# Graph neural network layer with edge messages, node sums and normalisation

A Trainium2 kernel in raw Bass, and a series of changes to it. Each change is traced through the code, then its result is given.

The edges are taken in groups of eight 128-edge tiles, and each group uses one of the twelve slots of `edge_in`. For a group, the Pool engine gathers rows of `x` by source index and the scalar engine places the edge attributes. The vector engine makes the one-hot destinations; the tensor engine transposes the tiles, runs both layers and sums the messages, and the vector engine adds the sums into a window of `sums`. Bodies of 24 groups are looped, and beside them lots of finished nodes are updated, normalised and stored. The order between engines comes only from semaphore counts, such as `s_xg` for gathered rows and `s_in_T` for transposed slots, and a second branch handles edge orders that do not fit the windows.

## The inputs

The reference program's inputs, by name, type and shape:

~~~text
x: float32 [12500, 64]
src: int32 [400000]
dst: int32 [400000]
edge_attr_16: float32 [400000, 16]
L0_gnn_W1: float32 [144, 64]
L0_gnn_b1: float32 [64]
L0_gnn_W2: float32 [64, 64]
L0_gnn_b2: float32 [64]
L0_gnn_W3: float32 [128, 64]
L0_gnn_b3: float32 [64]
~~~

## The kernel

This version passes the check below. Parts that the changes do not touch are left out, as marked.

~~~python
import concourse.bass as bass
import concourse.mybir as mybir
from contextlib import ExitStack
def gnn_layer(nc, x, src, dst, edge_attr, W1, b1, W2, b2, W3, b3, out):
    F32, I32, F32R = mybir.dt.float32, mybir.dt.int32, mybir.dt.float32r
    ALU, ACT, AX = mybir.AluOpType, mybir.ActivationFunctionType, mybir.AxisListType
    P = 128
    N, H = x.shape
    E, D = edge_attr.shape
    T = 8
    HT = T // 2
    G = P * T
    FULL = E // G
    TT = (E - FULL * G) // P
    assert 0 < TT < T and E == FULL * G + TT * P and 2 * H == P and T * D == P
    NG = FULL + 1
    WIN = P - H - D
    LASTW = N - WIN
    IOTA = slice(WIN, 2 * WIN)
    OH, XS, EA = slice(0, WIN), slice(WIN, WIN + H), slice(WIN + H, P)
    NT = -(-N // P)
    NPAD = NT * P
    N0 = (NT - 1) * P
    NREM = N - N0
    EPS = 1e-5
    C = HT * P
    B = 24
    BODIES = FULL // B
    S = 12
    CH = 8
    RING = 3
    NW = 6
    LEAD = 3
    CHUNKS = FULL // CH
    assert B % S == 0 and B == CH * RING and B % NW == 0 and FULL - CHUNKS * CH < CH - 1 and FULL > BODIES * B
    LT = B * G * N // (E * P)
    LN = LT * P
    PER_GROUP = LN // B
    LOTS = BODIES - 1
    LAST_T = NT - LOTS * LT
    SETTLED = 4
    LOT_READ, LOT_SUM, LOT_ZC, LOT_SILU, LOT_MEAN, LOT_SQ, LOT_STD, LOT_NORM, LOT_STORE = 8, 9, 10, 11, 12, 13, 14, 15, 17
    assert LN % B == 0 and LAST_T == T and LT < T and SETTLED <= LOT_READ
    QF = FULL // P
    QR = FULL - QF * P
    Q = QF + 1
    PER_BODY = 12
    PICKED = T - 1
    PARTS = 2
    HB = C // H
    ROUNDS = 2
    PLACES = ROUNDS * HB
    SETS = -(-NT // PLACES)
    PLACE_MASK = P * (PLACES - 1)
    PIECES = [(r, c) for r in range(ROUNDS) for c in range(SETS) if c * PLACES + r * HB < NT]
    NP = len(PIECES)
    assert P * PLACES * (1 << (SETS - 1).bit_length()) > NPAD and PER_BODY % 2 == 0
    AFTER_SUMS, AFTER_SECOND, AFTER_FIRST = range(3)
    SPOTS = 3 * B
    def spot(piece):
        return piece * SPOTS // (PER_BODY * NP)
    KEY_MASK = sum(P * PLACES << i for i in range((SETS - 1).bit_length())) + P - 1
    BEGUN = [spot(i * NP) for i in range(PER_BODY)]
    HALF = [spot(i * NP + sum(r == 0 for r, _ in PIECES) - 1) for i in range(PER_BODY)]
    ENDED = [spot(i * NP + NP - 1) for i in range(PER_BODY)]
    KEYED = [min(h + 1, e) for h, e in zip(HALF, ENDED)]
    TARGET = [e // 3 + 3 for e in ENDED]
    assert len(set(t % B for t in TARGET)) == PER_BODY and max(TARGET) < B + S
    FIRST_PICK, BODY_OF = min(TARGET), {t % B: i for i, t in enumerate(TARGET)}
    def picked(g):
        i = BODY_OF.get(g % B)
        return i is not None and 0 <= (g - TARGET[i]) // B < BODIES
    def tiles_of(g):
        return TT if g == FULL else T - picked(g)
    def rows_landed(k, v):
        def upto(g):
            return sum(tiles_of(h) for h in range(g % S, g + 1, S))
        if isinstance(k, int):
            return 16 * upto(k * B + v)
        each = upto(2 * B + v) - upto(B + v)
        assert all(upto(q * B + v) == upto(B + v) + (q - 1) * each for q in range(1, BODIES) if q * B + v < FULL)
        return k * (16 * each) + 16 * (upto(B + v) - each)
    ctx = ExitStack()
    with ctx:
        def sb(name, shape, dt=F32):
            return ctx.enter_context(nc.sbuf_tensor(name, shape, dt))
        def pb(name, banks=()):
            return ctx.enter_context(nc.psum_tensor(name, [P, *banks, C], F32))
        def sem(name):
            return ctx.enter_context(nc.semaphore(name))
        node_d = nc.dram_tensor("node_terms", [NPAD, 2 * H], F32, kind="Internal").ap()
        sums = sb("sums", [P, NPAD])
        parts = sb("parts", [P, PARTS, NT, H], F32R)
        edge_in = sb("edge_in", [P, S, T, P])
        src_i = sb("src_i", [P, RING, CH, T], I32)
        dst_i = sb("dst_i", [P, RING, CH, T], I32)
        ea = sb("ea", [P, RING, CH, T * D])
        dst_g = sums[:, 0:Q * G].bitcast(I32).rearrange("p (q e) -> p q e", e=G)
        xs = sums[:, Q * G:Q * G + NT * H].rearrange("p (k f) -> p k f", f=H)
        at_first, at_last = (sums[:, Q * G + NT * H + i * G:Q * G + NT * H + (i + 1) * G] for i in range(2))
        assert (Q + 2) * G + NT * H <= NPAD
        ident = sb("ident", [P, P])
        iota = sb("iota", [P, P])
# ... lines 104 to 167 left out
        s_flag = sem("general_known")
        s_split = sem("split_step")
        s_xT = sem("x_transposed")
        s_xTc = sem("x_T_copied")
        s_node = sem("node_terms_done")
        s_nodec = sem("node_terms_copied")
        s_noded = [sem("node_terms_stored0"), sem("node_terms_stored1")]
        s_clear = sem("sums_cleared")
        s_src = [sem(f"src_loaded{q}") for q in range(RING)]
        s_dst = [sem(f"dst_loaded{q}") for q in range(RING)]
        s_ea = [sem(f"ea_loaded{q}") for q in range(RING)]
        s_tail = sem("tail_src_loaded")
        s_tail_dst = sem("tail_dst_loaded")
        s_tail_ea = sem("tail_ea_loaded")
        s_win = [sem(f"window_loaded{w}") for w in range(NW)]
        s_xg = [sem(f"x_gathered{s}") for s in range(S)]
        s_eac = sem("ea_placed")
        s_rel = sem("dst_rel_made")
        s_oh = sem("onehot_made")
        s_in_T = sem("edge_in_transposed")
        s_in_c = sem("edge_in_copied")
        s_z1 = sem("z1_done")
        s_h = sem("h_done")
        s_z2 = sem("z2_done")
        s_biased = sem("z2_biased")
        s_msg = sem("messages_done")
        s_cut = sem("tail_cut")
        s_every = sem("tiles_summed")
        s_masked = sem("messages_masked")
        s_other = sem("second_node_summed")
        s_pair = sem("pair_made")
# ... lines 199 to 233 left out
        ANY = 2
        SRC, DST = 0, 1
        REST = CHUNKS * CH
# ... lines 237 to 249 left out
        BANKS = [(k, min(k + HT, NT)) for k in range(0, NT, HT)]
# ... lines 251 to 253 left out
        def row(w):
            return w.rearrange("(a n) -> a n", a=1)
        def column(w):
            return w.rearrange("(n a) -> n a", a=1)
        msg_all = msg[:, :, :, :].rearrange("p c a f -> p (c a f)")
        def done(k, v):
            return k * B + (v + 1)
        def ring(v):
            return v // CH % RING, v % CH
        def loaded(k, v):
            return k * 16 + 16 * (v // B + 1)
        @block.sync
        def _(sp):
            def load_chunk(c, q):
                sp.dma_start(src_i[:, q, :, :], src_c[c]).then_inc(s_src[q], 16)
                sp.dma_start(dst_i[:, q, :, :], dst_c[c]).then_inc(s_dst[q], 16)
                sp.dma_start(ea[:, q, :, :], ea_c[c]).then_inc(s_ea[q], 16)
            def load_rest(q):
                many = FULL - REST
                sp.dma_start(src_i[:, q, 0:many, :], src_r).then_inc(s_src[q], 16)
                sp.dma_start(dst_i[:, q, 0:many, :], dst_r).then_inc(s_dst[q], 16)
                sp.dma_start(ea[:, q, 0:many, :], ea_r).then_inc(s_ea[q], 16)
                sp.dma_start(src_i[:, q, many, 0:TT], src_t).then_inc(s_tail, 16)
                sp.dma_start(dst_i[:, q, many, 0:TT], dst_t).then_inc(s_tail_dst, 16)
                sp.dma_start(dst_i[:, q, many, TT:T], no_node[:, TT:T]).then_inc(s_tail_dst, 16)
                sp.dma_start(ea[:, q, many, 0:TT * D], ea_t).then_inc(s_tail_ea, 16)
            sp.dma_start(src_i[:, 0, :, :], src_c[0]).then_inc(s_src[0], 16)
            sp.dma_start(dst_g[:, 0:QF, :],
                         dst[0:QF * P * G].rearrange("(q p e) -> p q e", p=P, e=G)).then_inc(s_dst_g, 16)
            sp.wait_ge(s_zeroed, 1)
            sp.dma_start(dst_g[0:QR, QF, :],
                         dst[QF * P * G:FULL * G].rearrange("(p e) -> p e", e=G)).then_inc(s_dst_g, 16)
            sp.dma_start(dst_g[QR:QR + 1, QF, 0:TT * P], row(dst[FULL * G:E])).then_inc(s_dst_g, 16)
            sp.dma_start(dst_g[QR:QR + 1, QF, TT * P:G],
                         row(dst[FULL * G:FULL * G + G - TT * P])).then_inc(s_dst_g, 16)
            sp.dma_start(tail_dst[:, :], dst_t).then_inc(s_dst_g, 16)
            sp.dma_start(xs[:, 0:NT - 1, :],
                         x[0:N0, :].rearrange("(k p) f -> p k f", p=P)).then_inc(s_x, 16)
            sp.dma_start(xs[0:NREM, NT - 1, :], x[N0:N, :]).then_inc(s_x, 16)
            sp.dma_start(src_i[:, 1, :, :], src_c[1]).then_inc(s_src[1], 16)
            sp.dma_start(dst_i[:, 0, :, :], dst_c[0]).then_inc(s_dst[0], 16)
            sp.dma_start(ea[:, 0, :, :], ea_c[0]).then_inc(s_ea[0], 16)
# ... lines 296 to 305 left out
            def load_window(g, w):
                at = sp.value_load(base_i[0:1, bass.ds(g, 1)], min_val=0, max_val=LASTW)
                sp.dma_start(w_in[OH, w, :], node_d[bass.ds(at, WIN), 0:H]).then_inc(s_win[w], 16)
            def load_lot(n, b):
                sp.wait_ge(lots.out, n * 16 + 16)
                sp.dma_start(y[:, 0:LT, :], x[bass.ds(b * LN, LN), :].rearrange("(k p) f -> p k f", p=P)).then_inc(lots.x, 16)
                sp.dma_start(term[:, 0:LT, :],
                             node_d[bass.ds(b * LN, LN), H:2 * H].rearrange("(k p) f -> p k f", p=P)).then_inc(lots.term, 16)
            def store_lot(n, b):
                sp.wait_ge(lots.norm, n + 1)
                sp.dma_start(out[bass.ds(b * LN, LN), :].rearrange("(k p) f -> p k f", p=P), y[:, 0:LT, :]).then_inc(lots.out, 16)
            def body(k, with_lot=True, last=False):
                for u in range(B):
                    if with_lot and u == 0:
# ... lines 320 to 329 left out
            def redo(first):
                with sp.Fori(0, LOTS) as b:
                    load_lot(b + first, b)
                    store_lot(b + first, b)
                sp.wait_ge(lots.out, 16 * (first + LOTS + 1))
            for n in range(2):
                sp.wait_ge(s_noded[n], 16 * len(BANKS[n::2]))
            with sp.If(general == 0):
                for g in range(NW):
# ... lines 339 to 350 left out
            with sp.Else():
# ... lines 352 to 356 left out
                def load_any(g):
                    sp.dma_start(src_i[:, 0, 0, :], src_v[g]).then_inc(a_load, 16)
                    sp.dma_start(dst_i[:, 0, 0, :], dst_v[g]).then_inc(a_load, 16)
                    sp.dma_start(ea[:, 0, 0, :], ea_v[g]).then_inc(a_load, 16)
                load_any(0)
                with sp.Fori(1, FULL) as g:
                    sp.wait_ge(a_added, g * NT)
                    sp.nop(nofuse=True)
                    load_any(g)
                sp.wait_ge(a_added, FULL * NT)
                sp.dma_start(src_i[:, 0, 0, 0:TT], src_t).then_inc(a_load, 16)
                sp.dma_start(dst_i[:, 0, 0, 0:TT], dst_t).then_inc(a_load, 16)
                sp.dma_start(ea[:, 0, 0, 0:TT * D], ea_t).then_inc(a_load, 16)
                sp.wait_ge(s_sums, 1)
                redo(0)
# ... lines 372 to 378 left out
            sp.wait_ge(final.out, 32)
        @block.gpsimd
        def _(pool):
            nc.gpsimd.memset(ident[:], 0.0).then_inc(s_ident, 1)
            pool.wait_ge(s_ident, 1)
            nc.gpsimd.affine_select(out=ident[:], in_=ident[:], compare_op=ALU.not_equal, fill=1.0, base=0,
                                    pattern=[[-1, P]], channel_multiplier=1).then_inc(s_ident, 1)
            nc.gpsimd.iota(iota[:], pattern=[[1, P]], base=0, channel_multiplier=0,
                           allow_small_or_imprecise_dtypes=True).then_inc(s_const, 1)
            nc.gpsimd.iota(early[:], pattern=[[P * PER_GROUP, Q]], base=-PER_GROUP * SETTLED, channel_multiplier=PER_GROUP,
                           allow_small_or_imprecise_dtypes=True).then_inc(s_const, 1)
            nc.gpsimd.iota(key_of[:], pattern=[[P * PLACES, SETS]], base=0, channel_multiplier=1,
                           allow_small_or_imprecise_dtypes=True).then_inc(s_const, 1)
            nc.gpsimd.iota(place_of[:], pattern=[[P, PLACES]], base=0, channel_multiplier=0,
                           allow_small_or_imprecise_dtypes=True).then_inc(s_const, 1)
            def gather(indices, to_slot, tiles, arrived):
                for t in range(tiles):
                    pool.indirect_dma_start(
                        out=edge_in[:, to_slot, t, XS], out_offset=None, in_=x[:, :],
                        in_offset=bass.IndirectOffsetOnAxis(ap=indices[:, t:t + 1], axis=0),
                    ).then_inc(arrived, 16)
            def fill(k, v, tiles):
                q, column_of = ring(v)
                if column_of == 0:
                    pool.wait_ge(s_src[q], loaded(k, v))
                    pool.nop(nofuse=True)
                gather(src_i[:, q, column_of, :], v % S, tiles, s_xg[v % S])
            for g in range(S):
                fill(0, g, tiles_of(g))
            pool.wait_ge(s_flag, 1)
            general = pool.value_load(flags_i[0:1, 0:1], min_val=0, max_val=1)
            with pool.If(general == 0):
                def refill(k, v, tiles):
                    pool.wait_ge(s_in_T, done(k, v - S))
                    pool.nop(nofuse=True)
                    fill(k, v, tiles)
                turns = (FULL - S) // B
                with pool.Fori(0, turns) as k:
                    for v in range(S, S + B):
                        refill(k, v, T - ((v % B) in BODY_OF))
                for g in range(S + turns * B, FULL):
                    refill(0, g, tiles_of(g))
                pool.wait_ge(s_in_T, FULL - S + 1)
                pool.wait_ge(s_tail, 16)
                gather(src_i[:, ring(FULL)[0], FULL % CH, :], FULL % S, TT, s_xg[FULL % S])
            with pool.Else():
                def gather_both(tiles):
                    gather(src_i[:, 0, 0, :], SRC, tiles, a_gath[SRC])
                    gather(dst_i[:, 0, 0, :], DST, tiles, a_gath[DST])
                with pool.Fori(0, FULL) as g:
                    pool.wait_ge(a_load, g * 48 + 48)
                    pool.nop(nofuse=True)
                    gather_both(T)
                pool.wait_ge(a_load, FULL * 48 + 48)
                gather_both(TT)
        @block.scalar
        def _(act):
            act.wait_ge(s_zeroed, 2)
            loads = [(w_in[XS, w, :], W1[0:H, :]) for w in range(NW)]
            loads += [(w_in[EA, w, :], W1[2 * H:2 * H + D, :]) for w in range(NW)]
# ... lines 439 to 443 left out
            loads += [(b2_rep[:, :], row(b2).to_broadcast([P, H])), (b_node[:, 1, :], row(b3).to_broadcast([P, H]))]
            assert len(loads) == n_weights
            for to, of in loads:
                act.dma_start(to, of).then_inc(s_w, 16)
            nc.scalar.activation(tables[:, :], zero_col[:, :], ACT.Silu, bias=zero_col[:, :])
            for n, (a, b) in enumerate(BANKS):
                act.wait_ge(s_xT, n + 1)
                if n >= 2:
                    act.wait_ge(s_node, n - 1)
                nc.scalar.copy(in_T[:, n % 2, 0:(b - a) * H], in_ps[:, n % 2, 0:(b - a) * H]).then_inc(s_xTc, 1)
            act.wait_ge(s_split, 2 * len(BANKS))
            nc.scalar.copy(sums[:, NPAD // 2:NPAD], zero_col[:, :].to_broadcast([P, NPAD - NPAD // 2])).then_inc(s_clear, 1)
            def place_ea(k, v, tail=False):
                q, column_of = ring(v)
                act.wait_ge(s_ea[q], loaded(k, v))
                if tail:
                    act.wait_ge(s_tail_ea, 16)
                nc.scalar.copy(edge_in[:, v % S, :, EA],
                               ea[:, q, column_of, :].rearrange("p (t d) -> p t d", d=D)).then_inc(s_eac, 1)
            def copy_inputs(k, v):
                act.wait_ge(s_in_T, done(k, v))
                nc.scalar.copy(in_T[:, :, :], in_ps[:, :, :]).then_inc(s_in_c, 1)
            def first_silu(k, v):
                act.wait_ge(s_z1, done(k, v))
                nc.scalar.activation(h_T[:, :], z1_ps[:, :], ACT.Silu, bias=b1_col[:, :]).then_inc(s_h, 1)
            def second_silu(k, v):
                act.wait_ge(s_biased, done(k, v))
                nc.scalar.activation(z2_ps[:, :], z2_ps[:, :], ACT.Silu, bias=zero_col[:, :]).then_inc(s_msg, 1)
            act.wait_ge(s_flag, 1)
            general = act.value_load(flags_i[0:1, 0:1], min_val=0, max_val=1)
            late = act.value_load(flags_i[1:2, 0:1], min_val=0, max_val=1)
            def read_lot(n, b):
                nc.scalar.copy(lot_T[:, :], sums[:, bass.ds(b * LN, LN)]).then_inc(lots.read, 1)
            def update(of, n, m):
                act.wait_ge(of.summed, n + 1)
                nc.scalar.activation(term[:, 0:m, :], term[:, 0:m, :], ACT.Silu, bias=zero_col[:, :]).then_inc(of.upd, 1)
            def deviation(of, n, m):
                act.wait_ge(of.var, n + 1)
                nc.scalar.activation(rstd[:, 0:m], var[:, 0:m], ACT.Sqrt).then_inc(of.std, 1)
                nc.scalar.activation(tables[:, :], zero_col[:, :], ACT.Silu, bias=zero_col[:, :])
            def step(k, u, with_lot=False):
                copy_inputs(k, u + 1)
                if not (isinstance(k, int) and k * B + u + LEAD > FULL):
                    place_ea(k, u + LEAD, tail=isinstance(k, int) and k * B + u + LEAD == FULL)
                second_silu(k, u)
                if with_lot and u == LOT_READ:
                    act.wait_ge(s_added, k * B + SETTLED)
                    read_lot(k - 1, k - 1)
                if with_lot and u == LOT_SILU:
                    update(lots, k - 1, LT)
                if with_lot and u == LOT_STD:
                    deviation(lots, k - 1, LT)
                first_silu(k, u + 1)
            def redo(first):
                with act.Fori(0, LOTS) as b:
                    act.wait_ge(s_sums, 1)
                    read_lot(b + first, b)
                    update(lots, b + first, LT)
                    deviation(lots, b + first, LT)
            with act.If(general == 0):
                for g in range(LEAD):
                    place_ea(0, g)
                copy_inputs(0, 0)
                first_silu(0, 0)
                for u in range(B):
                    step(0, u)
                with act.Fori(1, BODIES) as k:
                    for u in range(B):
                        step(k, u, with_lot=True)
                for u in range(FULL - BODIES * B):
                    step(BODIES, u)
                second_silu(0, FULL)
                with act.If(late == 1):
                    redo(LOTS)
            with act.Else():
                def any_group(g, loaded_to, tiles):
                    act.wait_ge(a_load, loaded_to)
                    nc.scalar.copy(edge_in[:, SRC, 0:tiles, EA],
                                   ea[:, 0, 0, 0:tiles * D].rearrange("p (t d) -> p t d", d=D)).then_inc(a_eac, 1)
                    act.wait_ge(a_z1, g + 1)
                    nc.scalar.activation(h_T[:, :], z1_ps[:, :], ACT.Silu, bias=b1_col[:, :]).then_inc(a_h, 1)
                    act.wait_ge(a_biased, g + 1)
                    nc.scalar.activation(msg_all, msg_all, ACT.Silu, bias=zero_col[:, :]).then_inc(a_msg, 1)
                act.wait_ge(a_clear, 1)
                with act.Fori(0, FULL) as g:
                    any_group(g, g * 48 + 48, T)
                any_group(FULL, FULL * 48 + 48, TT)
                redo(0)
            update(final, 0, LAST_T)
            deviation(final, 0, LAST_T)
        @block.vector
        def _(dve):
            steps = [0]
            def step_of(ins):
                ins.then_inc(s_chk, 1)
                steps[0] += 1
                dve.wait_ge(s_chk, steps[0])
# ... lines 541 to 569 left out
            def at_ends(dst_of, first, last, n, out_of):
                for to, of in ((first, 0), (last, n - 1)):
                    ins = nc.vector.tensor_tensor(to, dst_of, dst_of[:, :, of:of + 1].to_broadcast(dst_of.shape), ALU.is_equal)
                step_of(ins)
                step_of(nc.vector.tensor_tensor(first, first, last, ALU.max))
                return nc.vector.tensor_reduce(out_of, first, AX.XY, ALU.min)
# ... lines 576 to 587 left out
            step_of(nc.vector.tensor_copy(base_i[:, :], z1_ps[0:1, 0:Q * P]))
            nc.vector.tensor_scalar(flags_i[:, :], outside_all[:, :], 0.0, None, ALU.is_gt).then_inc(s_flag, 1)
            dve.wait_ge(s_x, 16 * 2)
            dve.wait_ge(s_w, 16 * n_weights)
            for n, (a, b) in enumerate(BANKS):
                first, second = (parts[:, i, a:b, :] for i in range(PARTS))
                nc.vector.tensor_copy(first, xs[:, a:b, :]).then_inc(s_split, 1)
                dve.wait_ge(s_split, n * 2 + 1)
                nc.vector.tensor_sub(second, xs[:, a:b, :], first).then_inc(s_split, 1)
                dve.wait_ge(s_node, n + 1)
                if n >= 2:
                    dve.wait_ge(s_noded[n % 2], 16 * (n // 2))
                nc.vector.tensor_add(staged[n % 2][:, 0:(b - a) * P].rearrange("p (k c) -> p k c", c=P),
                                     pick_ps[n % 2][:, 0:(b - a) * P].rearrange("p (k c) -> p k c", c=P),
                                     b_node[:, :, :].rearrange("p a f -> p (a f)").unsqueeze(1).to_broadcast([P, b - a, P])
                                     ).then_inc(s_nodec, 1)
            dve.wait_ge(s_split, 2 * len(BANKS))
            nc.vector.memset(sums[:, 0:NPAD // 2], 0.0).then_inc(s_clear, 1)
            def window_start(g):
                return dve.value_load(base_i[0:1, bass.ds(g, 1)], min_val=0, max_val=LASTW)
# ... lines 608 to 619 left out
            def bias_z2():
                return nc.vector.tensor_add(msg[:, :, :, :].rearrange("p c a f -> p (c a) f"),
                                            z2_ps[:, :].rearrange("p (k f) -> p k f", f=H),
                                            b2_rep[:, :].unsqueeze(1).to_broadcast([P, T, H]))
            def add_bias(k, v):
                dve.wait_ge(s_z2, done(k, v))
                z2 = z2_ps[:, :].rearrange("p (k f) -> p k f", f=H)
                nc.vector.tensor_add(z2, z2, b2_rep[:, :].unsqueeze(1).to_broadcast([P, T, H])).then_inc(s_biased, 1)
            def pair_messages(k, v, tail=False):
# ... lines 629 to 645 left out
                dve.wait_ge(s_other, done(k, v))
                nc.vector.tensor_sub(pair[:, v % 2, 0, :], every[:, :], pair[:, v % 2, 1, :]).then_inc(s_pair, 1)
            def add_messages(k, v):
                at = window_start(k * B + v)
                dve.wait_ge(s_agg, done(k, v))
                window = sums[:, bass.ds(at, WIN)]
                nc.vector.tensor_add(window, window, agg_ps[:, OH]).then_inc(s_added, 1)
            def find_rows(k, i):
# ... lines 654 to 657 left out
                of = src_i[:, q, column_of, PICKED:PICKED + 1]
                nc.vector.tensor_scalar(find_i[:, 0:1], of, KEY_MASK, None, ALU.bitwise_and).then_inc(s_find, 1)
                nc.vector.tensor_scalar(find_i[:, 1:2], of, PLACE_MASK, None, ALU.bitwise_and).then_inc(s_find, 1)
                dve.wait_ge(s_find, n * 3 + 2)
                nc.vector.tensor_copy(find[:, :], find_i[:, :]).then_inc(s_find, 1)
                dve.wait_ge(s_find, n * 3 + 3)
                nc.vector.tensor_scalar(key_diag[:, :], ident[:, :], find[:, 0:1], None, ALU.mult).then_inc(s_diag, 1)
                for r in range(ROUNDS):
                    nc.vector.tensor_tensor(hot_place[r][:, i % 2, :], place_of[:, r * HB:r * HB + HB],
                                            find[:, 1:2].to_broadcast([P, HB]), ALU.is_equal)
            def make_rows(k, i):
                n = k * PER_BODY + i
                dve.wait_ge(s_keys, n + 1)
                nc.vector.tensor_tensor(rows_T[:, i % 2, :, :], pick_ps[0][:, 0:P].unsqueeze(1).to_broadcast([P, SETS, P]),
                                        key_of[:, :].unsqueeze(2).to_broadcast([P, SETS, P]), ALU.is_equal).then_inc(s_rowsT, 1)
# ... lines 673 to 683 left out
            def place_rows(k, i):
                n = k * PER_BODY + i
                dve.wait_ge(s_picked, n * ROUNDS + ROUNDS)
                nc.vector.tensor_reduce(edge_in[:, TARGET[i] % S, PICKED, XS], kept[:, :, :].rearrange("p k f -> p f k"),
                                        AX.X, ALU.add).then_inc(s_row, 1)
# ... lines 689 to 703 left out
            def add_term(of, n, m):
                dve.wait_ge(of.z3, n + 1)
                dve.wait_ge(of.term, n * 16 + 16)
                nc.vector.tensor_add(term[:, 0:m, :], term[:, 0:m, :],
                                     upd_ps[:, 0:m * H].rearrange("p (k f) -> p k f", f=H)).then_inc(of.summed, 1)
            def mean(of, n, m, x_loaded):
                dve.wait_ge(of.upd, n + 1)
                dve.wait_ge(of.x, x_loaded)
                nc.vector.tensor_add(y[:, 0:m, :], y[:, 0:m, :], term[:, 0:m, :]).then_inc(of.res, 1)
                dve.wait_ge(of.res, n + 1)
                nc.vector.tensor_reduce(total[:, 0:m], y[:, 0:m, :], AX.X, ALU.add).then_inc(of.tot, 1)
            def squares(of, n, m):
                dve.wait_ge(of.tot, n + 1)
                nc.vector.scalar_tensor_tensor(out=y[:, 0:m, :], in0=total[:, 0:m].unsqueeze(2).to_broadcast([P, m, H]),
                                               scalar=-1.0 / H, in1=y[:, 0:m, :], op0=ALU.mult, op1=ALU.add).then_inc(of.cen, 1)
                dve.wait_ge(of.cen, n + 1)
                nc.vector.tensor_mul(term[:, 0:m, :], y[:, 0:m, :], y[:, 0:m, :]).then_inc(of.sq, 1)
            def variance(of, n, m):
                dve.wait_ge(of.sq, n + 1)
                nc.vector.tensor_reduce(var[:, 0:m], term[:, 0:m, :], AX.X, ALU.add).then_inc(of.sqr, 1)
                dve.wait_ge(of.sqr, n + 1)
                nc.vector.tensor_scalar(var[:, 0:m], var[:, 0:m], 1.0 / H, EPS, ALU.mult, ALU.add).then_inc(of.var, 1)
            def normalise(of, n, m):
                dve.wait_ge(of.std, n + 1)
                nc.vector.reciprocal(rstd[:, 0:m], rstd[:, 0:m]).then_inc(of.rstd, 1)
                dve.wait_ge(of.rstd, n + 1)
                nc.vector.tensor_mul(y[:, 0:m, :], y[:, 0:m, :],
                                     rstd[:, 0:m].unsqueeze(2).to_broadcast([P, m, H])).then_inc(of.norm, 1)
            def step(k, u, first=False, with_picks=True, with_lot=False):
                if with_lot and u == LOT_READ + 1:
                    dve.wait_ge(lots.read, k)
                if not (first and u == 0):
                    add_messages(k, u - 1)
                if with_picks:
                    beside(k, u, AFTER_SUMS)
                add_bias(k, u)
                at = u + LEAD
                if not (isinstance(k, int) and k * B + at > FULL):
                    prepare(k, at, tail=isinstance(k, int) and k * B + at == FULL)
                if with_picks:
                    beside(k, u, AFTER_SECOND)
                if with_lot and u == LOT_ZC:
                    add_term(lots, k - 1, LT)
                if with_lot and u == LOT_MEAN:
                    mean(lots, k - 1, LT, k * 16)
                if with_lot and u == LOT_SQ:
                    squares(lots, k - 1, LT)
                if with_lot and u == LOT_SQ + 1:
                    variance(lots, k - 1, LT)
                if with_lot and u == LOT_NORM:
                    normalise(lots, k - 1, LT)
                pair_messages(k, u)
                if with_picks:
                    beside(k, u, AFTER_FIRST)
            def redo(first):
                with dve.Fori(0, LOTS) as b:
                    add_term(lots, b + first, LT)
                    mean(lots, b + first, LT, (b + first) * 16 + 16)
                    squares(lots, b + first, LT)
                    variance(lots, b + first, LT)
                    normalise(lots, b + first, LT)
            with dve.If(general == 0):
# ... lines 766 to 773 left out
                with dve.Fori(1, BODIES) as k:
                    for u in range(B):
                        step(k, u, with_lot=True)
                for u in range(FULL - BODIES * B):
                    step(BODIES, u, with_picks=False)
                add_messages(0, FULL - 1)
                add_bias(0, FULL)
                pair_messages(0, FULL, tail=True)
                add_messages(0, FULL)
                dve.wait_ge(s_added, NG)
# ... lines 784 to 786 left out
            with dve.Else():
                any_tiles = edge_in[:, ANY, :, :]
                def any_group(g, loaded_to, tiles):
                    if tiles < T:
                        dve.wait_ge(a_rel, FULL * (NT + 1))
                        nc.vector.memset(dst_rel[:, 0, tiles:T], -1.0)
                    dve.wait_ge(a_load, loaded_to)
                    nc.vector.tensor_copy(dst_rel[:, 0, 0:tiles], dst_i[:, 0, 0, 0:tiles]).then_inc(a_rel, 1)
                    for ends in (SRC, DST):
                        dve.wait_ge(a_T, g * 2 + (ends + 1))
                        nc.vector.tensor_copy(in_T[:, 0, :], in_ps[:, 0, :])
                        nc.vector.tensor_copy(in_T[:, 1, :], in_ps[:, 1, :]).then_inc(a_Tc, 1)
                    dve.wait_ge(a_z2, g + 1)
                    bias_z2().then_inc(a_biased, 1)
                    with dve.Fori(0, NT) as k:
                        dve.wait_ge(a_rel, g * (NT + 1) + k + 1)
                        nc.vector.tensor_tensor(
                            any_tiles, iota[:, :].unsqueeze(1).to_broadcast([P, T, P]),
                            dst_rel[:, 0, :].unsqueeze(2).to_broadcast([P, T, P]), ALU.is_equal).then_inc(a_oh, 1)
                        dve.wait_ge(a_oh, g * NT + k + 1)
                        nc.vector.tensor_scalar(dst_rel[:, 0, :], dst_rel[:, 0, :], float(-P), None,
                                                ALU.add).then_inc(a_rel, 1)
                        dve.wait_ge(a_agg, g * NT + k + 1)
                        window = sums[H:P, bass.ds(k * P, P)]
                        nc.vector.tensor_add(window, window, agg_ps[H:P, 0:P]).then_inc(a_added, 1)
                for s in range(S):
                    dve.wait_ge(s_xg[s], 16 * tiles_of(s))
                nc.vector.memset(edge_in[:, SRC:DST + 1, :, :], 0.0).then_inc(a_clear, 1)
                with dve.Fori(0, FULL) as g:
                    any_group(g, g * 48 + 48, T)
                any_group(FULL, FULL * 48 + 48, TT)
                dve.wait_ge(a_added, NG * NT)
                nc.vector.memset(done_mark[:, :], 0.0).then_inc(s_sums, 1)
                redo(0)
            add_term(final, 0, LAST_T)
            mean(final, 0, LAST_T, 32)
            squares(final, 0, LAST_T)
            variance(final, 0, LAST_T)
            normalise(final, 0, LAST_T)
        @block.tensor
        def _(pe):
            pe.wait_ge(s_ident, 2)
            pe.wait_ge(s_chk, 2)
            nc.tensor.matmul(z1_ps[:, 0:Q * P], ones[:, :], base_diag[:, :, :].rearrange("p q c -> p (q c)"),
                             start=True, stop=True).then_inc(s_base, 1)
            pe.wait_ge(s_chk, 9 + 3 * (Q + 1))
            nc.tensor.transpose(z2_ps[0:2, 0:P], outside[:, :], ident[:, :]).then_inc(s_out_T, 1)
            pe.wait_ge(s_x, 16 * 2)
            pe.wait_ge(s_w, 16 * n_weights)
            for n in range(len(BANKS) + 1):
                if n < len(BANKS):
                    a, b = BANKS[n]
                    if n >= 2:
# ... lines 840 to 844 left out
                if n:
# ... lines 846 to 849 left out
                    for j in range((b - a) // 2):
                        last = nc.tensor.matmul(pick_ps[(n - 1) % 2][:, j * 2 * P:(j + 1) * 2 * P],
                                                in_T[:, (n - 1) % 2, j * P:(j + 1) * P],
                                                w_node[:, :, :, :].rearrange("p a b f -> p (a b f)"), start=True, stop=True)
                    last.then_inc(s_node, 1)
            pe.wait_ge(s_nodec, len(BANKS))
            pe.wait_ge(s_flag, 1)
            def transpose_tiles(s):
                for t in range(T):
                    last = nc.tensor.transpose(in_ps[:, t // HT, t % HT * P:(t % HT + 1) * P],
                                               edge_in[:, s, t, :], ident[:, :])
                return last
            def transpose_inputs(k, v):
                pe.wait_ge(s_oh, done(k, v))
                pe.wait_ge(s_eac, done(k, v))
                pe.wait_ge(s_xg[v % S], rows_landed(k, v))
                i = BODY_OF.get(v % B)
                if i is not None and (not isinstance(k, int) or picked(k * B + v)):
                    pe.wait_ge(s_row, (k + (v - TARGET[i]) // B) * PER_BODY + (i + 1))
                transpose_tiles(v % S).then_inc(s_in_T, 1)
            def first_layer(k, v):
                pe.wait_ge(s_win[v % NW], k * (16 * (B // NW)) + 16 * (v // NW + 1))
                pe.wait_ge(s_in_c, done(k, v))
                nc.tensor.matmul(z1_ps[0:H, :], w_in[:, v % NW, :], in_T[:, 0, :], start=True, stop=True)
                nc.tensor.matmul(z1_ps[H:P, :], w_in[:, v % NW, :], in_T[:, 1, :], start=True, stop=True).then_inc(s_z1, 1)
            def by_edges():
                for c in range(HT):
                    last = nc.tensor.matmul(z2_ps[:, c * P:(c + 1) * P], h_T[:, c * P:(c + 1) * P], w2_bd[:, :],
                                            start=True, stop=True)
                return last
            def second_layer(k, v):
                pe.wait_ge(s_h, done(k, v))
                by_edges().then_inc(s_z2, 1)
            def sum_messages(k, v, tail=False):
                pe.wait_ge(s_pair, done(k, v))
                for i, tile in ((0, 0), (1, TT - 1 if tail else T - 1)):
                    last = nc.tensor.matmul(agg_ps[i * H:(i + 1) * H, OH], pair[:, v % 2, i, :], edge_in[:, v % S, tile, OH],
                                            start=True, stop=True)
                last.then_inc(s_agg, 1)
            def spread_keys(k, i):
                n = k * PER_BODY + i
                if not (isinstance(k, int) and n == 0):
                    pe.wait_ge(s_picked, n * ROUNDS - 1)
                pe.wait_ge(s_diag, n + 1)
                nc.tensor.matmul(pick_ps[0][:, 0:P], ones[:, :], key_diag[:, :], start=True, stop=True).then_inc(s_keys, 1)
            def pick_piece(k, i, piece):
                n = k * PER_BODY + i
# ... lines 897 to 899 left out
                if piece == 0:
                    pe.wait_ge(s_rowsT, n + 1)
                done_with = (r, c + 1) not in PIECES
                for j in range(PARTS):
                    last = nc.tensor.matmul(pick_ps[r][:, 0:(b - a) * H], rows_T[:, i % 2, c, :],
# ... lines 905 to 908 left out
            def beside(k, u, place):
                for piece in range(PER_BODY * NP):
                    if spot(piece) == 3 * u + place:
                        pick_piece(k, piece // NP, piece % NP)
                for i in range(PER_BODY):
                    if KEYED[i] == 3 * u + place:
                        spread_keys(k, i + 1)
            general = pe.value_load(flags_i[0:1, 0:1], min_val=0, max_val=1)
            late = pe.value_load(flags_i[1:2, 0:1], min_val=0, max_val=1)
            def update(of, n, m, lot):
                for t in range(m):
                    last = nc.tensor.matmul(upd_ps[:, t * H:(t + 1) * H], lot[:, t * P:(t + 1) * P], w3a[:, :],
                                            start=True, stop=True)
                last.then_inc(of.z3, 1)
            def step(k, u, first=False, with_picks=True, with_lot=False):
                transpose_inputs(k, u + 1)
                if not (first and u == 0):
                    sum_messages(k, u - 1)
                if with_picks:
                    beside(k, u, AFTER_SUMS)
                second_layer(k, u)
                if with_picks:
                    beside(k, u, AFTER_SECOND)
                if with_lot and u == LOT_SUM:
                    pe.wait_ge(lots.read, k)
                    update(lots, k - 1, LT, lot_T)
                first_layer(k, u + 1)
                if with_picks:
                    beside(k, u, AFTER_FIRST)
            def redo(first):
                with pe.Fori(0, LOTS) as b:
                    pe.wait_ge(lots.read, b + (first + 1))
                    update(lots, b + first, LT, lot_T)
                pe.wait_ge(lots.summed, first + LOTS)
# ... lines 943 to 960 left out
                def any_group(g, gathered):
                    pe.wait_ge(a_eac, g + 1)
                    for ends, w in ((SRC, w_in[:, 0, :]), (DST, w_dst[:, :])):
                        pe.wait_ge(a_gath[ends], gathered)
                        transpose_tiles(ends).then_inc(a_T, 1)
                        pe.wait_ge(a_Tc, g * 2 + (ends + 1))
                        for half in range(2):
                            last = nc.tensor.matmul(z1_ps[half * H:(half + 1) * H, :], w, in_T[:, half, :],
                                                    start=(ends == SRC), stop=(ends == DST))
                    last.then_inc(a_z1, 1)
                    pe.wait_ge(a_h, g + 1)
                    by_edges().then_inc(a_z2, 1)
                    pe.wait_ge(a_msg, g + 1)
                    pe.nop(nofuse=True)
                    with pe.Fori(0, NT) as k:
                        pe.wait_ge(a_oh, g * NT + k + 1)
                        for t in range(T):
                            last = nc.tensor.matmul(agg_ps[H:P, 0:P], msg[:, t % HT, t // HT, :], edge_in[:, ANY, t, :],
                                                    start=(t == 0), stop=(t == T - 1))
                        last.then_inc(a_agg, 1)
# ... lines 981 to 986 left out
_INS = ["x", "src", "dst", "edge_attr_16", "L0_gnn_W1", "L0_gnn_b1", "L0_gnn_W2", "L0_gnn_b2", "L0_gnn_W3", "L0_gnn_b3"]
def kernel(**inputs):
# ... lines 989 to 994 left out
    for name in _INS:
        a = _np.ascontiguousarray(inputs[name])
        arrays[f"in_{name}_dram"] = a
        args.append(nc.dram_tensor(f"in_{name}_dram", a.shape, _mybir.dt.from_np(a.dtype), kind="ExternalInput").ap())
    out = nc.dram_tensor("out_0_dram", inputs["x"].shape, _mybir.dt.float32, kind="ExternalOutput").ap()
# ... lines 1000 to 1003 left out
~~~

## The check

Each version is built for the chip and then run in the instruction-level simulator with its race detector on. The run must end, and the outputs must be finite and agree with the reference within bounds. A version can fail by a data race (a PSUM bank conflict among them), a semaphore race, a deadlock, NaN or inf, wrong values, a read of memory that it has not written, or a refusal by the build. The simulator fills memory that was never written with NaN and refuses most reads of bytes that still belong to an earlier tile.

## Change 1, to the kernel above

~~~diff
--- before.py
+++ after.py
@@ -493,7 +493,6 @@
                     update(lots, k - 1, LT)
                 if with_lot and u == LOT_STD:
                     deviation(lots, k - 1, LT)
-                first_silu(k, u + 1)
             def redo(first):
                 with act.Fori(0, LOTS) as b:
                     act.wait_ge(s_sums, 1)
@@ -505,14 +504,15 @@
                     place_ea(0, g)
                 copy_inputs(0, 0)
                 first_silu(0, 0)
+                copy_inputs(0, 1)
+                second_silu(0, 0)
                 for u in range(B):
                     step(0, u)
-                with act.Fori(1, BODIES) as k:
+                for k in range(1, BODIES):
                     for u in range(B):
                         step(k, u, with_lot=True)
                 for u in range(FULL - BODIES * B):
                     step(BODIES, u)
-                second_silu(0, FULL)
                 with act.If(late == 1):
                     redo(LOTS)
             with act.Else():
~~~

On the scalar engine, `first_silu` leaves `step`, a `copy_inputs(0, 1)` and a `second_silu(0, 0)` run before the steps, the body loop becomes a Python loop, and `second_silu(0, FULL)` goes. Two things are to be checked: whether `copy_inputs` and `second_silu` run once per group on that group's data, and whether `s_h` reaches `done(k, v)` for every `second_layer`.

`step(0, 0)` on the scalar engine opens with `copy_inputs(0, 1)`, and the added line has already run it once; `second_silu(0, 0)` also runs twice. Both copies wait only for `s_in_T` >= 2. The first raises `s_in_c` to 2, which is all that PE's `first_layer(0, 1)` asks of the copies. PE's next step opens with `transpose_inputs(0, 2)`, which waits for `s_oh`, for `s_eac` >= 3 (met by the three early `place_ea` calls) and for `s_xg[2]`, and not for a second copy. So `transpose_tiles` can write both banks of `in_ps` while the second copy reads them. Nothing orders the two. The Trainium skill's page "PSUM — Partial Sum Buffer" states that two engines in one bank and quadrant at once collide, and that reads can return wrong data.

`first_silu(0, 0)` is the only call left in this branch, so `s_h` stops at 1, while `second_layer(0, 1)` waits for 2 and could never run. That second fault stands behind `transpose_inputs(0, 2)` in PE's order, so the conflict on `in_ps` is met first.

Verdict: it fails with a data race.

Result: the version failed with a data race.

~~~text
PsumBankConflict: PSUM bank conflict (core 0): Activation READ(in_ps) and the earlier PE WRITE(in_ps) both use PSUM bank 0, partitions 0-31, and nothing orders them: the earlier instruction is PE instruction #143 and engine Activation is only synchronized with PE instructions through #129. Two engines may not access one 2048-byte PSUM bank within the same 32-partition quadrant at the same time, reads included and whether or not their bytes overlap (here partitions 0-127 on PE and 0-127 on Activation): the bank is one single-ported RAM per partition and the hardware does not arbitrate. On trn2 the NEFF runs to completion and NRT reports TRAINIUM_NC_ERROR_TYPE_PSUM_COLLISION (NRT_EXEC_COMPLETED_WITH_ERR, code 1004), a colliding read can return corrupted data and a colliding Activation or DVE write is mostly dropped; measured for every pairing of a PE write, an Activation read or write and a DVE read or write in one block, clean across quadrants and across banks. Order the two with a semaphore wait, or put them on different banks. (neuron-cc's scheduler fences such pairs, in a pass concourse does not run; Tile serializes the accesses to each PSUM bank.)
[cut]
~~~

## Change 2, to the kernel above

~~~diff
--- before.py
+++ after.py
@@ -72,14 +72,19 @@
         return i is not None and 0 <= (g - TARGET[i]) // B < BODIES
     def tiles_of(g):
         return TT if g == FULL else T - picked(g)
-    def rows_landed(k, v):
+    PAIRS = T // 2
+    LAST_PAIR = T - 2
+    def last_of(g):
+        return tiles_of(g) if g == FULL else tiles_of(g) - LAST_PAIR
+    def rows_landed(k, v, bodies=range(1, BODIES)):
         def upto(g):
-            return sum(tiles_of(h) for h in range(g % S, g + 1, S))
+            return sum(last_of(h) for h in range(g + 1))
         if isinstance(k, int):
             return 16 * upto(k * B + v)
-        each = upto(2 * B + v) - upto(B + v)
-        assert all(upto(q * B + v) == upto(B + v) + (q - 1) * each for q in range(1, BODIES) if q * B + v < FULL)
-        return k * (16 * each) + 16 * (upto(B + v) - each)
+        one, two, *_ = bodies
+        each = upto(two * B + v) - upto(one * B + v)
+        assert all(upto(q * B + v) == upto(one * B + v) + (q - one) * each for q in bodies if q * B + v < FULL)
+        return k * (16 * each) + 16 * (upto(one * B + v) - one * each)
     ctx = ExitStack()
     with ctx:
         def sb(name, shape, dt=F32):
~~~

`rows_landed` now sums `last_of`, the tiles from `LAST_PAIR` on, over all groups up to the given one, and takes a range of bodies. Two things are to be checked: whether its value matches what the gathers have added to `s_xg[v % S]` when the group's rows are in `edge_in`, and whether its formula in `k` holds for every looped body.

`gather` still adds 16 per tile to `s_xg[v % S]`. `TARGET` is never below 3, so group 0 is unpicked, and Pool's first `fill` issues its eight gathers with no wait between them, taking `s_xg[0]` to 128. `rows_landed(0, 0)` is now 16 * `last_of(0)`, that is 16 * (8 - 6) = 32. `transpose_inputs` waits for that and then reads all eight tiles of the slot. With eight gathers in flight, the 32 can come from the first two, the last two or a mix. The wait is a semaphore race, and PE may read rows that have not landed.

For a looped body, 24 groups hold 12 picks, so `each` is 24 * 2 - 12 = 36 and the formula in `k` is linear. It counts the wrong thing: every group's last tiles, against one slot's semaphore. At group 5 it asks for at least 16 * (12 - 3) = 144, where `s_xg[5]` has at most 128 until group 17's `refill`, which waits for `s_in_T` >= 6 behind that same PE wait. That deadlock lies behind group 0's race.

Verdict: it fails with a semaphore race.

Result: the version failed with a semaphore race.

~~~text
SemaphoreRace: PE (I-7155) waits for semaphore $136 x_gathered0 >= 32, which can be met by Pool (I-1703) (incremented it to 16), Pool (I-1706) (incremented it to 32) and also by Pool (I-1721) (incremented it to 112), Pool (I-1724) (incremented it to 128): on hardware the wait may pass after either.
~~~

## Change 3, to the kernel above

~~~diff
--- before.py
+++ after.py
@@ -72,14 +72,19 @@
         return i is not None and 0 <= (g - TARGET[i]) // B < BODIES
     def tiles_of(g):
         return TT if g == FULL else T - picked(g)
-    def rows_landed(k, v):
+    PAIRS = T // 2
+    LAST_PAIR = T - 2
+    def last_of(g):
+        return tiles_of(g) if g == FULL else tiles_of(g) - LAST_PAIR
+    def rows_landed(k, v, bodies=range(1, BODIES)):
         def upto(g):
-            return sum(tiles_of(h) for h in range(g % S, g + 1, S))
+            return sum(last_of(h) for h in range(g + 1))
         if isinstance(k, int):
             return 16 * upto(k * B + v)
-        each = upto(2 * B + v) - upto(B + v)
-        assert all(upto(q * B + v) == upto(B + v) + (q - 1) * each for q in range(1, BODIES) if q * B + v < FULL)
-        return k * (16 * each) + 16 * (upto(B + v) - each)
+        one, two, *_ = bodies
+        each = upto(two * B + v) - upto(one * B + v)
+        assert all(upto(q * B + v) == upto(one * B + v) + (q - one) * each for q in bodies if q * B + v < FULL)
+        return k * (16 * each) + 16 * (upto(one * B + v) - one * each)
     ctx = ExitStack()
     with ctx:
         def sb(name, shape, dt=F32):
@@ -180,7 +185,8 @@
         s_tail_dst = sem("tail_dst_loaded")
         s_tail_ea = sem("tail_ea_loaded")
         s_win = [sem(f"window_loaded{w}") for w in range(NW)]
-        s_xg = [sem(f"x_gathered{s}") for s in range(S)]
+        s_pair_of_x = [sem(f"x_pair_gathered{j}") for j in range(PAIRS - 1)]
+        s_xg = sem("x_gathered")
         s_eac = sem("ea_placed")
         s_rel = sem("dst_rel_made")
         s_oh = sem("onehot_made")
@@ -391,18 +397,29 @@
                            allow_small_or_imprecise_dtypes=True).then_inc(s_const, 1)
             nc.gpsimd.iota(place_of[:], pattern=[[P, PLACES]], base=0, channel_multiplier=0,
                            allow_small_or_imprecise_dtypes=True).then_inc(s_const, 1)
-            def gather(indices, to_slot, tiles, arrived):
-                for t in range(tiles):
+            def gather_tile(indices, to_slot, t, arrived):
                     pool.indirect_dma_start(
                         out=edge_in[:, to_slot, t, XS], out_offset=None, in_=x[:, :],
                         in_offset=bass.IndirectOffsetOnAxis(ap=indices[:, t:t + 1], axis=0),
                     ).then_inc(arrived, 16)
+            def gather(indices, to_slot, tiles, arrived):
+                for t in range(tiles):
+                    gather_tile(indices, to_slot, t, arrived)
+            TURNS = range((FULL - S) // B)
             def fill(k, v, tiles):
                 q, column_of = ring(v)
                 if column_of == 0:
                     pool.wait_ge(s_src[q], loaded(k, v))
                     pool.nop(nofuse=True)
-                gather(src_i[:, q, column_of, :], v % S, tiles, s_xg[v % S])
+                for t in range(tiles):
+                    pair, second = t // 2, t % 2
+                    if second and pair:
+                        pool.wait_ge(s_pair_of_x[pair - 1], k * (32 * B) + 32 * (v + 1))
+                        pool.nop(nofuse=True)
+                    elif second and not (isinstance(k, int) and k * B + v == 0):
+                        pool.wait_ge(s_xg, rows_landed(k, v - 1, TURNS))
+                        pool.nop(nofuse=True)
+                    gather_tile(src_i[:, q, column_of, :], v % S, t, s_xg if t >= LAST_PAIR else s_pair_of_x[pair])
             for g in range(S):
                 fill(0, g, tiles_of(g))
             pool.wait_ge(s_flag, 1)
@@ -412,7 +429,7 @@
                     pool.wait_ge(s_in_T, done(k, v - S))
                     pool.nop(nofuse=True)
                     fill(k, v, tiles)
-                turns = (FULL - S) // B
+                turns = len(TURNS)
                 with pool.Fori(0, turns) as k:
                     for v in range(S, S + B):
                         refill(k, v, T - ((v % B) in BODY_OF))
@@ -420,7 +437,7 @@
                     refill(0, g, tiles_of(g))
                 pool.wait_ge(s_in_T, FULL - S + 1)
                 pool.wait_ge(s_tail, 16)
-                gather(src_i[:, ring(FULL)[0], FULL % CH, :], FULL % S, TT, s_xg[FULL % S])
+                gather(src_i[:, ring(FULL)[0], FULL % CH, :], FULL % S, TT, s_xg)
             with pool.Else():
                 def gather_both(tiles):
                     gather(src_i[:, 0, 0, :], SRC, tiles, a_gath[SRC])
@@ -809,8 +826,7 @@
                         dve.wait_ge(a_agg, g * NT + k + 1)
                         window = sums[H:P, bass.ds(k * P, P)]
                         nc.vector.tensor_add(window, window, agg_ps[H:P, 0:P]).then_inc(a_added, 1)
-                for s in range(S):
-                    dve.wait_ge(s_xg[s], 16 * tiles_of(s))
+                dve.wait_ge(s_xg, rows_landed(0, S - 1))
                 nc.vector.memset(edge_in[:, SRC:DST + 1, :, :], 0.0).then_inc(a_clear, 1)
                 with dve.Fori(0, FULL) as g:
                     any_group(g, g * 48 + 48, T)
@@ -862,7 +878,7 @@
             def transpose_inputs(k, v):
                 pe.wait_ge(s_oh, done(k, v))
                 pe.wait_ge(s_eac, done(k, v))
-                pe.wait_ge(s_xg[v % S], rows_landed(k, v))
+                pe.wait_ge(s_xg, rows_landed(k, v))
                 i = BODY_OF.get(v % B)
                 if i is not None and (not isinstance(k, int) or picked(k * B + v)):
                     pe.wait_ge(s_row, (k + (v - TARGET[i]) // B) * PER_BODY + (i + 1))
~~~

One `s_xg` now counts every group's last-pair gathers, `s_pair_of_x` counts the earlier pairs, and `fill` waits for the previous pair before issuing a pair's second tile. Two things are to be checked: whether `s_xg` at `rows_landed(k, v)` implies that all the group's gathered tiles have landed, whatever its tile count, and whether gathers sharing a semaphore, the tail's included, cannot satisfy one another's waits.

In `fill`, tiles 0 to 5 count on `s_pair_of_x`, and tile 6 with tile 7, if there is one, on `s_xg`. Tile 7 is issued after a wait for tiles 4 and 5; a picked group ends at tile 6 and has no such wait. The Trainium skill's page "DMA: Bandwidth & Descriptors" states that all 16 engines of a Pool-issued DMA post the increment, each after every earlier write of its engine. Tile 6's full 16 therefore covers tiles 4 and 5, whatever the tile count.

Between full groups, tile 1 waits for `rows_landed(k, v - 1, TURNS)` before the new tile 6 is issued, so two last pairs never share the count. The tail's `gather` puts all `TT` tiles on `s_xg` after waiting only for `s_in_T` >= `FULL - S + 1` and `s_tail`, which free the slot and bring the indices. Group `FULL - 1` may still be in flight below R = `rows_landed(0, FULL - 1)`, and the tail adds up to 16 * `TT` more. Its increments from fast engines can stand in for missing ones, so PE's wait for R is a semaphore race and may admit unlanded rows.

Verdict: it fails with a semaphore race.

Result: the version failed with a semaphore race.

~~~text
SemaphoreRace: PE (I-9788) waits for semaphore $139 x_gathered >= 9408, which can be met by Pool (I-3572) (incremented it to 9392), Pool (I-3577) (incremented it to 9408) and also by Pool (I-3591) (incremented it to 9472), Pool (I-3594) (incremented it to 9488): on hardware the wait may pass after either.
~~~

## Change 4, to the kernel above

~~~diff
--- before.py
+++ after.py
@@ -72,14 +72,19 @@
         return i is not None and 0 <= (g - TARGET[i]) // B < BODIES
     def tiles_of(g):
         return TT if g == FULL else T - picked(g)
-    def rows_landed(k, v):
+    PAIRS = T // 2
+    LAST_PAIR = T - 2
+    def last_of(g):
+        return tiles_of(g) if g == FULL else tiles_of(g) - LAST_PAIR
+    def rows_landed(k, v, bodies=range(1, BODIES)):
         def upto(g):
-            return sum(tiles_of(h) for h in range(g % S, g + 1, S))
+            return sum(last_of(h) for h in range(g + 1))
         if isinstance(k, int):
             return 16 * upto(k * B + v)
-        each = upto(2 * B + v) - upto(B + v)
-        assert all(upto(q * B + v) == upto(B + v) + (q - 1) * each for q in range(1, BODIES) if q * B + v < FULL)
-        return k * (16 * each) + 16 * (upto(B + v) - each)
+        one, two, *_ = bodies
+        each = upto(two * B + v) - upto(one * B + v)
+        assert all(upto(q * B + v) == upto(one * B + v) + (q - one) * each for q in bodies if q * B + v < FULL)
+        return k * (16 * each) + 16 * (upto(one * B + v) - one * each)
     ctx = ExitStack()
     with ctx:
         def sb(name, shape, dt=F32):
@@ -391,18 +396,27 @@
                            allow_small_or_imprecise_dtypes=True).then_inc(s_const, 1)
             nc.gpsimd.iota(place_of[:], pattern=[[P, PLACES]], base=0, channel_multiplier=0,
                            allow_small_or_imprecise_dtypes=True).then_inc(s_const, 1)
-            def gather(indices, to_slot, tiles, arrived):
+            PACED = range(2, T, 2)
+            def gather(indices, to_slot, tiles, arrived, already=None):
                 for t in range(tiles):
+                    if already is not None and t in PACED:
+                        pool.wait_ge(arrived, already + 16 * (t - 1))
+                        pool.nop(nofuse=True)
                     pool.indirect_dma_start(
                         out=edge_in[:, to_slot, t, XS], out_offset=None, in_=x[:, :],
                         in_offset=bass.IndirectOffsetOnAxis(ap=indices[:, t:t + 1], axis=0),
                     ).then_inc(arrived, 16)
+            def landed_already(k, v):
+                def upto(g):
+                    return 16 * sum(tiles_of(h) for h in range(g % S, g, S))
+                return k * (upto(v + B) - upto(v)) + upto(v)
             def fill(k, v, tiles):
                 q, column_of = ring(v)
                 if column_of == 0:
                     pool.wait_ge(s_src[q], loaded(k, v))
                     pool.nop(nofuse=True)
-                gather(src_i[:, q, column_of, :], v % S, tiles, s_xg[v % S])
+                gather(src_i[:, q, column_of, :], v % S, tiles, s_xg[v % S],
+                       None if isinstance(k, int) else landed_already(k, v))
             for g in range(S):
                 fill(0, g, tiles_of(g))
             pool.wait_ge(s_flag, 1)
~~~

`rows_landed` now sums `last_of` over all groups up to the given one, and looped refills wait on the slot's `s_xg` before tiles 2, 4 and 6. Two things are to be checked: whether each paced wait in `gather` names a count that shows which gathers have landed, and whether `rows_landed(k, v)` matches what `s_xg[v % S]` holds once that group's rows are in `edge_in`.

`landed_already(0, 12)` is 16 * `tiles_of(0)` = 128, since `TARGET` is never below 3 and group 0 is unpicked. Group 12 issues tiles 0 and 1 back to back on `s_xg[0]` and waits for 128 + 16 = 144 before tile 2. Increments of either gather can supply that 16, so the count names neither. This is a fault, though the wait only spaces gathers. Group 12's `refill` starts with a wait for `s_in_T` >= 1, so it lies behind PE's transposes of group 0.

Those transposes wait for `s_xg[0]` >= `rows_landed(0, 0)`, now 16 * `last_of(0)` = 16 * (8 - 6) = 32. The first fills pass `k` = 0, an int, so `already` is None and group 0's eight gathers go out unpaced, adding 128. Any of the eight can contribute to the 32, the last two as well as the first two. PE then reads all eight tiles of the slot. This semaphore race is met before the paced one, and on a chip it would let PE transpose rows that have not arrived.

Verdict: it fails with a semaphore race.

Result: the version failed with a semaphore race.

~~~text
SemaphoreRace: PE (I-7339) waits for semaphore $136 x_gathered0 >= 32, which can be met by Pool (I-1703) (incremented it to 16), Pool (I-1706) (incremented it to 32) and also by Pool (I-1721) (incremented it to 112), Pool (I-1724) (incremented it to 128): on hardware the wait may pass after either.
~~~
